# A change to a kernel

A Trainium2 kernel in Tile for eight cores. Each change is traced through the code before it is run; then its result is given, and at the end why.

## The inputs

From the reference program:

~~~python
kernel_name = 'mk_xattn_ffn_d1_seqx_r4_cef4a8'
~~~

The reference program's inputs, by name, type and shape, before any split over the cores:

~~~text
x: bfloat16 [16, 256, 512]
ctx_2048: bfloat16 [16, 256, 512]
L0_xattn_Wq: bfloat16 [256, 256]
L0_xattn_bq: bfloat16 [256]
L0_xattn_Wk: bfloat16 [256, 256]
L0_xattn_bk: bfloat16 [256]
L0_xattn_Wv: bfloat16 [256, 256]
L0_xattn_bv: bfloat16 [256]
L0_xattn_Wo: bfloat16 [256, 256]
L0_xattn_bo: bfloat16 [256]
L0_ffn_A: bfloat16 [8, 64, 512]
L0_ffn_B: bfloat16 [8, 512, 64]
L0_ffn_Wr: bfloat16 [8, 512]
L0_ffn_br: bfloat16 [8]
~~~

## The kernel

This version passes the check below.

~~~python
from concourse import bass, masks, mybir
from concourse.libnrt import ArmIdentity
from concourse.kernels.custom_comms.operand import get_peer_info
F32 = mybir.dt.float32
BF16 = mybir.dt.bfloat16
AF = mybir.ActivationFunctionType
ALU = mybir.AluOpType
ET = mybir.EngineType
N_ARMS = 512
SAFE_SCORE = 60.0
def input_shard_spec():
    sh = (("core_a", "core_b", "hbm"), None, None)
    return {"x": sh, "ctx_2048": sh}
def arm_routes():
    ids = [ArmIdentity(k, n=N_ARMS) for k in range(N_ARMS)]
    pa_of = {(a.node_id_4, a.logical): a.pa for a in ids}
    routes = {}
    for a in ids:
        base = a.logical - a.logical % 8
        dst = pa_of[(a.node_id_4, base)]
        peer = get_peer_info(a.pa, dst)
        counts = []
        for r in range(1, 8):
            counts.append(get_peer_info(pa_of[(a.node_id_4, base + r)], dst).peer_dma_mask.bit_count())
        routes[int(a)] = (a.logical % 8, peer, counts)
    return routes
def kernel(tc, ins, outs):
    nc = tc.nc
    x, ctx = ins["x"], ins["ctx_2048"]
    out = outs[0]
    out_v = out[:, :, :].rearrange("(r b) (c p) t -> b c p r t", b=2, p=128)
    routes = arm_routes()
    with (
        tc.sbuf_pool(name="const", bufs=1) as cp,
        tc.sbuf_pool(name="work", bufs=2) as wp,
        tc.sbuf_pool(name="pexp", bufs=6) as pp,
        tc.psum_pool(name="ps", bufs=1) as ps_all,
    ):
        recv = [[cp.tile([128, 8, 512], BF16, name=f"recv{b}{c}") for c in range(2)] for b in range(2)]
        x_sb = [cp.tile([128, 2, 512], BF16, name=f"x{b}") for b in range(2)]
        c_sb = [cp.tile([128, 2, 512], BF16, name=f"c{b}") for b in range(2)]
        w_n = {n: cp.tile([128, 2, 256], BF16, name=f"wn_{n}") for n in "qkvo"}
        a_n = cp.tile([128, 4, 512], BF16, name="a_n")
        b_n = cp.tile([128, 4, 8, 64], BF16, name="b_n")
        wr_n = cp.tile([8, 512], BF16, name="wr_n")
        rows = {n: cp.tile([1, 256], BF16, name=f"row_{n}") for n in "qkvo"}
        row_br = cp.tile([1, 8], BF16, name="row_br")
        def ld(eng, dst, src):
            eng.dma_start(out=dst, in_=src)
        def wsrc(n):
            return ins[f"L0_xattn_W{n}"][:, :].rearrange("(j p) c -> p j c", p=128)
        def csrc(t, b):
            return t[b, :, :].rearrange("(j p) t -> p j t", p=128)
        def row(n):
            return ins[f"L0_xattn_b{n}"][:].rearrange("(a c) -> a c", a=1)
        ld(nc.sync, x_sb[0][:, 0], csrc(x, 0)[:, 0])
        ld(nc.scalar, x_sb[0][:, 1], csrc(x, 0)[:, 1])
        ld(nc.sync, w_n["k"][:], wsrc("k"))
        ld(nc.scalar, w_n["q"][:], wsrc("q"))
        ld(nc.sync, c_sb[0][:], csrc(ctx, 0))
        ld(nc.sync, rows["k"][:], row("k"))
        ld(nc.sync, rows["q"][:], row("q"))
        ld(nc.sync, w_n["v"][:], wsrc("v"))
        ld(nc.sync, c_sb[1][:], csrc(ctx, 1))
        ld(nc.sync, x_sb[1][:], csrc(x, 1))
        ld(nc.sync, w_n["o"][:], wsrc("o"))
        for n in "vo":
            ld(nc.sync, rows[n][:], row(n))
        ld(nc.sync, a_n[:], ins["L0_ffn_A"][:, :, :].rearrange("e r d -> (e r) d").rearrange("(k p) d -> p k d", p=128))
        ld(nc.sync, wr_n[:], ins["L0_ffn_Wr"][:, :])
        ld(nc.sync, row_br[:], ins["L0_ffn_br"][:].rearrange("(a c) -> a c", a=1))
        bsrc = ins["L0_ffn_B"][:, :, :].rearrange("e (k p) r -> k p e r", p=128)
        for k in range(4):
            ld(nc.sync, b_n[:, k], bsrc[k])
        warm = cp.tile([128, 512], BF16, name="warm")
        nc.vector.memset(warm[:], 0.0)
        one_row = cp.tile([1, 128], BF16, name="one_row")
        nc.vector.memset(one_row[:], 1.0)
        neg_half = cp.tile([128, 2], F32, name="neg_half")
        nc.vector.memset(neg_half[:], -0.5)
        ident = cp.tile([128, 128], BF16, name="ident")
        masks.make_identity(nc, ident[:])
        head_mask = cp.tile([128, 8], F32, name="head_mask")
        nc.gpsimd.memset(head_mask[:], 1.0)
        nc.gpsimd.affine_select(out=head_mask[:], in_=head_mask[:], compare_op=ALU.is_ge, fill=0.0,
                                base=0, pattern=[[-16, 8]], channel_multiplier=1)
        nc.gpsimd.affine_select(out=head_mask[:], in_=head_mask[:], compare_op=ALU.is_ge, fill=0.0,
                                base=15, pattern=[[16, 8]], channel_multiplier=-1)
        iota8 = cp.tile([128, 8], F32, name="iota8")
        nc.gpsimd.iota(iota8[:], pattern=[[1, 8]], base=0, channel_multiplier=0, allow_small_or_imprecise_dtypes=True)
        wT = {n: cp.tile([128, 2, 256], BF16, name=f"wT_{n}") for n in "qkvo"}
        aT = cp.tile([128, 4, 512], BF16, name="aT")
        bT = cp.tile([128, 4, 512], BF16, name="bT")
        wrT = cp.tile([128, 4, 8], BF16, name="wrT")
        bias_all = cp.tile([128, 2, 2], F32, name="bias_all")
        bias_qk = {"k": bias_all[:, 0], "q": bias_all[:, 1]}
        bv_col = cp.tile([128, 2], BF16, name="bv_col")
        bo_col = cp.tile([128, 2], F32, name="bo_col")
        br_bc = cp.tile([128, 8], F32, name="br_bc")
        v_sb = [cp.tile([128, 4, 16, 17], BF16, name=f"v{b}") for b in range(2)]
        for b in range(2):
            nc.gpsimd.memset(v_sb[b][:, :, :, 16:17], 1.0)
        kz = [cp.tile([128, 8, 512], BF16, name=f"kz{b}") for b in range(2)]
        q_sb = [cp.tile([128, 2, 512], BF16, name=f"q{b}") for b in range(2)]
        k_sb = [cp.tile([128, 2, 512], BF16, name=f"k{b}") for b in range(2)]
        head_mask_b = cp.tile([128, 8], BF16, name="head_mask_b")
        nc.gpsimd.tensor_copy(head_mask_b[:], head_mask[:])
        pair_mask = cp.tile([128, 4], F32, name="pair_mask")
        nc.gpsimd.tensor_tensor(pair_mask[:], head_mask[:, 0:4], head_mask[:, 4:8], ALU.add)
        xn1 = [cp.tile([128, 2, 512], BF16, name=f"xn{b}") for b in range(2)]
        o_sb = [[cp.tile([128, 512], BF16, name=f"osb{b}{c}") for c in range(2)] for b in range(2)]
        attnT = [[cp.tile([128, 512], BF16, name=f"attnT{b}{g}") for g in range(2)] for b in range(2)]
        def bank(i, shape, dt=F32):
            key = "_".join(str(v) for v in shape)
            return ps_all.tile(shape, dt, name=f"bank{i}_{key}_{'f' if dt == F32 else 'b'}", offset=2048 * i)
        def m_ps(shape, dt=F32):
            return bank(7, shape, dt)
        def o_psum(shape, dt=F32):
            return bank(6, shape, dt)
        def dummy(ps, n):
            for _ in range(n):
                nc.tensor.matmul(ps, warm[:, 0:128], warm[:, 0:ps.shape[1]], start=True, stop=True)
        def prep_w(n, eng, bk=7):
            ps = bank(bk, [128, 2, 256], BF16)
            for cc in range(2):
                for oc in range(2):
                    nc.tensor.transpose(ps[:, cc, oc * 128:(oc + 1) * 128], w_n[n][:, oc, cc * 128:(cc + 1) * 128], ident[:])
            eng(wT[n][:], ps[:])
        def prep_bias(bk):
            ps = bank(bk, [128, 2, 2])
            for i, n in enumerate("kq"):
                for g in range(2):
                    nc.tensor.matmul(ps[:, i, g:g + 1], rows[n][:, g * 128:(g + 1) * 128], one_row[:, 0:1], start=True, stop=True)
            nc.scalar.copy(bias_all[:], ps[:])
        def prep_bo():
            ps = m_ps([128, 2])
            for g in range(2):
                sl = slice(g * 128, (g + 1) * 128)
                nc.tensor.matmul(ps[:, g:g + 1], rows["o"][:, sl], one_row[:, 0:1], start=True, stop=False)
                for cc in range(2):
                    nc.tensor.matmul(ps[:, g:g + 1], wT["o"][:, cc, sl], bv_col[:, cc:cc + 1], start=False, stop=cc == 1)
            nc.vector.tensor_copy(bo_col[:], ps[:])
        def prep_a(dc0):
            ps = m_ps([128, 2, 512], BF16)
            for i in range(2):
                for k in range(4):
                    nc.tensor.transpose(ps[:, i, k * 128:(k + 1) * 128], a_n[:, k, (dc0 + i) * 128:(dc0 + i + 1) * 128], ident[:])
            nc.vector.tensor_copy(aT[:, dc0:dc0 + 2], ps[:])
        def prep_b(ec0):
            ps = m_ps([128, 2, 512], BF16)
            for i in range(2):
                for k in range(4):
                    nc.tensor.transpose(ps[:, i, k * 128:(k + 1) * 128],
                                        b_n[:, k, 2 * (ec0 + i):2 * (ec0 + i) + 2, :].rearrange("p e r -> p (e r)"), ident[:])
            nc.vector.tensor_copy(bT[:, ec0:ec0 + 2], ps[:])
        def prep_small():
            ps = m_ps([128, 48])
            for g in range(2):
                nc.tensor.matmul(ps[:, g:g + 1], rows["v"][:, g * 128:(g + 1) * 128], one_row[:, 0:1], start=True, stop=True)
            nc.tensor.matmul(ps[:, 8:16], one_row[:], row_br[:], start=True, stop=True)
            for dc in range(4):
                nc.tensor.matmul(ps[:, 16 + 8 * dc:24 + 8 * dc], wr_n[:, dc * 128:(dc + 1) * 128], ident[0:8, 0:8], start=True, stop=True)
            nc.vector.tensor_copy(wrT[:], ps[:, 16:48].rearrange("p (c e) -> p c e", e=8))
            nc.vector.tensor_copy(br_bc[:], ps[:, 8:16])
            nc.vector.tensor_copy(bv_col[:], ps[:, 0:2])
        def rstd(mv, n):
            r = wp.tile([128, n], F32, name=f"rstd{n}")
            nc.vector.tensor_scalar(r[:], mv[:, :, 1], 1e-5, None, ALU.add)
            nc.gpsimd.tensor_tensor(r[:], r[:], neg_half[:, 0:n], ALU.pow)
            return r
        ln = {}
        def ln1_bn(b, j):
            if j == 0:
                ln[b] = (wp.tile([128, 2, 6], F32, name="ln_st2"), wp.tile([128, 2, 2], F32, name="ln_mv2"))
            nc.vector.bn_stats(ln[b][0][:, j], x_sb[b][:, j])
        def ln1_aggr(b):
            st6, mv = ln[b]
            for j in range(2):
                nc.vector.bn_aggr(mv[:, j], st6[:, j])
            ln[b] = (mv, rstd(mv, 2))
        def ln1_apply(b, js=(0, 1)):
            mv, r = ln[b]
            for j in js:
                nc.vector.tensor_scalar(xn1[b][:, j], x_sb[b][:, j], mv[:, j, 0:1], r[:, j:j + 1], ALU.subtract, ALU.mult)
        def proj_mm(n, b, g, ps, cc):
            src = c_sb[b] if n == "k" else xn1[b]
            nc.tensor.matmul(ps, wT[n][:, cc, g * 128:(g + 1) * 128], src[:, cc], start=cc == 0, stop=cc == 1)
        def proj(n, b, g):
            src = c_sb[b] if n == "k" else xn1[b]
            dst = (k_sb if n == "k" else q_sb)[b][:, g]
            ps = m_ps([128, 512])
            for cc in range(2):
                proj_mm(n, b, g, ps[:], cc)
            nc.vector.tensor_scalar(dst, ps[:], bias_qk[n][:, g:g + 1], None, ALU.add)
        def mk_kz(b, g, js, eng):
            for j in js:
                eng.tensor_scalar(kz[b][:, 4 * g + j], k_sb[b][:, g], pair_mask[:, j:j + 1], 0.0, ALU.mult, ALU.add)
        def proj_v(b, ss, bk=7):
            n = len(ss)
            ps = bank(bk, [128, n, 256])
            for i, s in enumerate(ss):
                for cc in range(2):
                    nc.tensor.matmul(ps[:, i], c_sb[b][:, cc, s * 128:(s + 1) * 128], wT["v"][:, cc], start=cc == 0, stop=cc == 1)
            for i, s in enumerate(ss):
                nc.vector.tensor_copy(v_sb[b][:, s, :, 0:16], ps[:, i].rearrange("p (h k) -> p h k", k=16))
        tiles = [(b, g, j, c) for b in range(2) for g in range(2) for j in range(4) for c in range(4)]
        st = {}
        def emit_qk(i):
            b, g, j, c = tiles[i]
            ps = bank(2 * (i % 3), [128, 2, 512])
            for half in range(2):
                rows_ = slice(64 * half, 64 * half + 64)
                nc.tensor.matmul(ps[:, half], kz[b][rows_, 4 * g + j, c * 128:(c + 1) * 128], q_sb[b][rows_, g], start=True, stop=True)
            return ps
        def emit_exp(ps):
            pt = pp.tile([128, 2, 512], BF16, name="p_exp")
            nc.scalar.activation(pt[:], ps[:], AF.Exp, scale=0.25)
            return pt
        def emit_pv(i, pt):
            b, g, j, c = tiles[i]
            jl = j % 2
            if jl == 0 and c == 0:
                st["o"] = o_psum([128, 4, 2, 2, 17])
            o_ps = st["o"]
            for half in range(2):
                for t in range(4):
                    nc.tensor.matmul(o_ps[:, t, jl, half], pt[:, half, t * 128:(t + 1) * 128], v_sb[b][:, c, 8 * g + 4 * half + j],
                                     start=(jl == 0 and c == 0 and half == 0 and t == 0),
                                     stop=(jl == 1 and c == 3 and half == 1 and t == 3), skip_group_check=True)
            if c == 3:
                if j == 0:
                    st["an"] = st["an", b, g] = wp.tile([128, 4, 2, 4, 16], BF16, name="attn_n")
                if i == len(tiles) - 5:
                    divide(st["an"], o_ps, j, [0])
                elif i == len(tiles) - 1:
                    divide(st["an"], o_ps, j - 1, [1])
                elif i == 31:
                    later.append(lambda: divide(st["an"], o_ps, j - 1, [0, 1]))
                elif jl == 1:
                    src = wp.tile([128, 4, 2, 2, 17], F32, name="o_raw")
                    nc.vector.tensor_copy(src[:], o_ps[:])
                    an = st["an"]
                    later.append(lambda: divide(an, src, j - 1, [0, 1], nc.gpsimd))
        later = []
        def divide(an, src, j0, jls, eng=nc.vector):
            n = len(jls)
            rd = wp.tile([128, 4, n, 2], F32, name=f"rden{n}")
            nc.vector.reciprocal(rd[:], src[:, :, jls[0]:jls[0] + n, :, 16])
            for jl in jls:
                eng.tensor_tensor(an[:, :, :, j0 + jl], src[:, :, jl, :, 0:16],
                                        rd[:, :, jl - jls[0]].unsqueeze(3).to_broadcast([128, 4, 2, 16]), ALU.mult)
        def attn_T(ps, ts, an):
            for k, t in enumerate(ts):
                nc.tensor.transpose(ps[:, k * 128:(k + 1) * 128], an[:, t].rearrange("p a h k -> p (a h k)"), ident[:])
        def attn_T_job(b, g):
            ps = m_ps([128, 512], BF16)
            attn_T(ps, range(4), st["an", b, g])
            nc.vector.tensor_copy(attnT[b][g][:], ps[:])
        sq = [cp.tile([128, 4, 512], BF16, name=f"sq{b}") for b in range(2)]
        nrm = [cp.tile([128, 2], BF16, name=f"nrm{b}") for b in range(2)]
        safe = [cp.tile([1, 1], mybir.dt.int32, name=f"safe{b}") for b in range(2)]
        safe_reg = {}
        def squares(b):
            for g in range(2):
                nc.gpsimd.tensor_tensor(sq[b][:, g], k_sb[b][:, g], k_sb[b][:, g], ALU.mult)
                nc.gpsimd.tensor_tensor(sq[b][:, 2 + g], q_sb[b][:, g], q_sb[b][:, g], ALU.mult)
        def norms(b):
            ps = m_ps([128, 2, 2, 4, 8])
            for i in range(4):
                for t in range(4):
                    nc.tensor.matmul(ps[:, i // 2, i % 2, t], sq[b][:, i, t * 128:(t + 1) * 128], head_mask_b[:], start=True, stop=True)
            nc.vector.tensor_reduce(nrm[b][:], ps[:].rearrange("p i g t h -> p i (g t h)"), mybir.AxisListType.X, ALU.max)
        def bound(b):
            ps = m_ps([1, 2, 128])
            for i in range(2):
                nc.tensor.matmul(ps[:, i], nrm[b][:, i:i + 1], ident[:], start=True, stop=True)
            top = wp.tile([1, 2], F32, name="top")
            nc.vector.tensor_reduce(top[:], ps[:], mybir.AxisListType.X, ALU.max)
            prod = wp.tile([1, 1], F32, name="prod")
            nc.vector.tensor_tensor(prod[:], top[:, 0:1], top[:, 1:2], ALU.mult)
            nc.vector.tensor_scalar(safe[b][:], prod[:], 16.0 * SAFE_SCORE * SAFE_SCORE, None, ALU.is_le)
        def load_safe(b):
            safe_reg[b] = nc.values_load(safe[b][0:1, 0:1], min_val=0, max_val=1,
                                         skip_runtime_bounds_check_because="a comparison writes only 0 or 1")
        def redo_attention(b):
            with tc.If(safe_reg[b] == 0):
                for g in range(2):
                    an = wp.tile([128, 4, 8, 16], BF16, name="an_safe")
                    with tc.For_i(0, 8, 1) as h, tc.For_i(0, 4, 1) as t:
                        kh = wp.tile([128, 512], BF16, name="kh_safe")
                        nc.vector.tensor_scalar(kh[:], k_sb[b][:, g], head_mask[:, bass.ds(h, 1)], None, ALU.mult)
                        ps = m_ps([128, 512])
                        nc.tensor.matmul(ps[:], q_sb[b][:, g, bass.ds(t * 128, 128)], kh[:], start=True, stop=True)
                        sc = wp.tile([128, 512], F32, name="sc_safe")
                        nc.vector.tensor_copy(sc[:], ps[:])
                        mx = wp.tile([128, 1], F32, name="mx_safe")
                        nc.vector.tensor_reduce(mx[:], sc[:], mybir.AxisListType.X, ALU.max)
                        nc.vector.tensor_scalar(mx[:], mx[:], -0.25, None, ALU.mult)
                        p = wp.tile([128, 512], BF16, name="p_safe")
                        nc.scalar.activation(p[:], sc[:], AF.Exp, bias=mx[:], scale=0.25)
                        pst = m_ps([128, 512], BF16)
                        for c in range(4):
                            nc.tensor.transpose(pst[:, c * 128:(c + 1) * 128], p[:, c * 128:(c + 1) * 128], ident[:])
                        pT = wp.tile([128, 512], BF16, name="pT_safe")
                        nc.vector.tensor_copy(pT[:], pst[:])
                        po = m_ps([128, 17])
                        for c in range(4):
                            nc.tensor.matmul(po[:], pT[:, c * 128:(c + 1) * 128], v_sb[b][:, c, bass.ds(h + 8 * g, 1), :].rearrange("p a k -> p (a k)"),
                                             start=c == 0, stop=c == 3)
                        rd = wp.tile([128, 1], F32, name="rd_safe")
                        nc.vector.reciprocal(rd[:], po[:, 16:17])
                        nc.vector.tensor_scalar(an[:, bass.ds(t, 1), bass.ds(h, 1), :].rearrange("p a b k -> p (a b k)"), po[:, 0:16], rd[:], None, ALU.mult)
                    ps = m_ps([128, 512], BF16)
                    for c in range(4):
                        nc.tensor.transpose(ps[:, c * 128:(c + 1) * 128], an[:, c].rearrange("p h k -> p (h k)"), ident[:])
                    nc.vector.tensor_copy(attnT[b][g][:], ps[:])
        T = [[dict() for _ in range(2)] for _ in range(2)]
        def wo_mm(b, oc, g, ps, start):
            nc.tensor.matmul(ps, wT["o"][:, g, oc * 128:(oc + 1) * 128], attnT[b][g][:], start=start, stop=g == 1)
        def ln2_stats(d, src):
            st6 = wp.tile([128, 1, 6], F32, name="ln_st1")
            mv = wp.tile([128, 1, 2], F32, name="ln_mv1")
            nc.vector.bn_stats(st6[:, 0], src)
            nc.vector.bn_aggr(mv[:, 0], st6[:, 0])
            d["mv"] = mv
        def xc_T(d, ps, dcs):
            for k, dc in enumerate(dcs):
                nc.tensor.transpose(ps[:, k * 128:(k + 1) * 128], d["xc"][:, dc * 128:(dc + 1) * 128], ident[:])
            if "xT" not in d:
                d["xT"] = wp.tile([128, 512], BF16, name="xT")
        def logits(d, ps):
            logits_mm(d, ps)
            logits_evac(d, ps)
            argmax(d)
        def logits_mm(d, ps):
            for dc in range(4):
                nc.tensor.matmul(ps, d["xT"][:, dc * 128:(dc + 1) * 128], wrT[:, dc], start=dc == 0, stop=dc == 3)
        def logits_evac(d, ps):
            d["lg"] = wp.tile([128, 8], F32, name="lg")
            nc.vector.scalar_tensor_tensor(d["lg"][:], ps, d["r"][:], br_bc[:], ALU.mult, ALU.add)
        def argmax(d):
            lg = d["lg"]
            mx = wp.tile([128, 8], F32, name="mx")
            nc.vector.max(mx[:], lg[:])
            ix = wp.tile([128, 8], mybir.dt.uint32, name="ix")
            nc.vector.max_index(ix[:], mx[:], lg[:])
            d["oh"] = wp.tile([128, 8], F32, name="oh")
            nc.vector.tensor_scalar(d["oh"][:], iota8[:], ix[:, 0:1], None, ALU.is_equal)
            nmx = wp.tile([128, 1], F32, name="nmx")
            nc.vector.tensor_scalar(nmx[:], mx[:, 0:1], -1.0, None, ALU.mult)
            d["nmx"] = nmx
        def weight(d):
            ex = wp.tile([128, 8], F32, name="ex")
            sm = wp.tile([128, 1], F32, name="sm")
            nc.scalar.activation(ex[:], d["lg"][:], AF.Exp, bias=d["nmx"][:], accum_out=sm[:])
            d["sm"] = sm
        def weight2(d):
            w = wp.tile([128, 1], F32, name="wgt")
            nc.vector.reciprocal(w[:], d["sm"][:])
            nc.vector.tensor_scalar(w[:], w[:], d["r"][:], 1.0 / 64.0, ALU.mult, ALU.mult)
            d["w"] = w
        def a_mm(d, ps, half, dcs):
            for dc in dcs:
                nc.tensor.matmul(ps, d["xT"][:, dc * 128:(dc + 1) * 128], aT[:, dc, 256 * half:256 * half + 256],
                                 start=dc == 0, stop=dc == 3)
        def mask_h(d, ps, half):
            if "hm" not in d:
                d["hm"] = wp.tile([128, 512], BF16, name="hm")
                d["hT"] = wp.tile([128, 512], BF16, name="hT")
            nc.vector.tensor_tensor(d["hm"][:, 256 * half:256 * half + 256].rearrange("p (e r) -> p e r", r=64),
                                    ps.rearrange("p (e r) -> p e r", r=64),
                                    d["oh"][:, 4 * half:4 * half + 4].unsqueeze(2).to_broadcast([128, 4, 64]), ALU.mult)
        def hm_T(d, ps, ecs):
            for k, ec in enumerate(ecs):
                nc.tensor.transpose(ps[:, k * 128:(k + 1) * 128], d["hm"][:, ec * 128:(ec + 1) * 128], ident[:])
        def y_mm(d, ps, cs, ecs):
            for ec in ecs:
                nc.tensor.matmul(ps, d["hT"][:, ec * 128:(ec + 1) * 128], bT[:, ec, cs], start=ec == 0, stop=ec == 3)
        def final(d, b, oc, ps, cs):
            nc.vector.scalar_tensor_tensor(o_sb[b][oc][:, cs], ps, d["w"][:], d["x2"][:, cs], ALU.mult, ALU.add)
        HALF = [slice(0, 256), slice(256, 512)]
        FULL = slice(0, 512)
        def t0_wo(oc):
            d = T[0][oc]
            ps = m_ps([128, 512])
            for g in range(2):
                wo_mm(0, oc, g, ps[:], g == 0)
            d["x2"] = wp.tile([128, 512], F32, name="x2")
            nc.vector.scalar_tensor_tensor(d["x2"][:], ps[:], bo_col[:, oc:oc + 1], x_sb[0][:, oc], ALU.add, ALU.add)
            ln2_stats(d, d["x2"][:])
            d["r"] = rstd(d["mv"], 1)
            if oc == 0:
                t0_xc(oc)
        def t0_xc(oc):
            d = T[0][oc]
            d["xc"] = wp.tile([128, 512], BF16, name="xc")
            nc.vector.tensor_scalar(d["xc"][:], d["x2"][:], d["mv"][:, 0, 0:1], None, ALU.subtract)
        def t0_T(oc):
            d = T[0][oc]
            ps = m_ps([128, 512], BF16)
            xc_T(d, ps, range(4))
            nc.vector.tensor_copy(d["xT"][:], ps[:])
        def t0_lg():
            ps = m_ps([128, 2, 8])
            for oc in range(2):
                logits_mm(T[0][oc], ps[:, oc])
            for oc in range(2):
                logits_evac(T[0][oc], ps[:, oc])
        def t0_a(oc, part):
            d = T[0][oc]
            if part == 0:
                d["psh"] = m_ps([128, 2, 256])
            for dc in (2 * part, 2 * part + 1):
                nc.tensor.matmul(d["psh"][:], d["xT"][:, dc * 128:(dc + 1) * 128], aT[:, dc], start=dc == 0, stop=dc == 3)
            if part == 1:
                for half in range(2):
                    mask_h(d, d["psh"][:, half], half)
        def t0_hT(oc):
            d = T[0][oc]
            ps = m_ps([128, 512], BF16)
            hm_T(d, ps, range(4))
            nc.vector.tensor_copy(d["hT"][:], ps[:])
        def t0_y(oc, part):
            d = T[0][oc]
            if part == 0:
                d["psy"] = m_ps([128, 512])
            y_mm(d, d["psy"][:], FULL, range(2 * part, 2 * part + 2))
            if part == 1:
                weight2(d)
                final(d, 0, oc, d["psy"][:], FULL)
        def arms():
            for arm in tc.SwitchCoreId([ET.Pool, ET.SP], n=N_ARMS):
                yield routes[int(arm)]
        def remote(cc, peer, b, c, rank, sem):
            cc.remote_dma(recv[b][c][:, rank], o_sb[b][c][:], remote_sem=sem, pid=peer.peer_pid,
                          routing_id=peer.peer_routing_id, dma_engine_mask=peer.peer_dma_mask)
        GROUPS = [[[1], [2], [4], [5, 6], [3], [7]], [[1, 2], [4, 5, 6], [3, 7]]]
        def send_mid(cc, b, c, sem, entry=False):
            rv = recv[b][c]
            for rank, peer, masks_of in arms():
                if rank == 0:
                    if entry:
                        cc.wait_entry_barrier(synchronizes=[rv[:]])
                    nc.sync.dma_start(out=out_v[b, c][:, 0], in_=o_sb[b][c][:])
                    cc.wait_inc(sem, sum(masks_of), acquire=[rv[:]])
                    nc.sync.dma_start(out=out_v[b, c][:, 1:8], in_=rv[:, 1:8])
                else:
                    remote(cc, peer, b, c, rank, sem)
        def send_last(cc, b, sems):
            sem = {}
            for c in range(2):
                for g in GROUPS[c]:
                    for r in g:
                        sem[c, r] = sems[c * 6 + GROUPS[c].index(g)]
            for rank, peer, masks_of in arms():
                if rank == 0:
                    def own(c):
                        nc.sync.dma_start(out=out_v[b, c][:, 0], in_=o_sb[b][c][:])
                    def rest(c, gs):
                        rv = recv[b][c]
                        for g in gs:
                            sl = slice(g[0], g[-1] + 1, g[-1] - g[-2] if len(g) > 1 else 1)
                            cc.wait_inc(sem[c, g[0]], sum(masks_of[r - 1] for r in g), acquire=[rv[:, sl]])
                            nc.sync.dma_start(out=out_v[b, c][:, sl], in_=rv[:, sl])
                    own(0)
                    rest(0, GROUPS[0][:5])
                    own(1)
                    rest(0, GROUPS[0][5:])
                    rest(1, GROUPS[1])
                else:
                    for c in range(2):
                        remote(cc, peer, b, c, rank, sem[c, rank])
        shared = [recv[b][c][:] for b in range(2) for c in range(2)]
        with (
            tc.collective(replica_groups=[list(range(8))], shared_outs=shared, sems=11) as cc,
            tc.manual_schedule(engines={ET.PE, ET.Activation, ET.DVE, ET.Pool, ET.SP}),
        ):
            sems = cc.sems
            dps = o_psum([128, 512])
            dummy(dps[:], 5)
            ln1_bn(0, 0)
            ln1_bn(0, 1)
            ln1_aggr(0)
            prep_w("k", nc.scalar.copy, 7)
            prep_w("q", nc.scalar.copy, 5)
            dummy(dps[:], 1)
            prep_bias(3)
            kps = bank(4, [128, 512])
            for c2 in range(2):
                proj_mm("k", 0, 0, kps[:], c2)
            ln1_apply(0)
            nc.vector.tensor_scalar(kz[0][:, 0], kps[:], bias_qk["k"][:, 0:1], pair_mask[:, 0:1], ALU.add, ALU.mult)
            prep_w("v", nc.scalar.copy, 7)
            dummy(dps[:], 1)
            qps = [bank(2, [128, 256]), bank(3, [128, 256])]
            for i in range(2):
                for c2 in range(2):
                    nc.tensor.matmul(qps[i][:], wT["q"][:, c2, 0:128], xn1[0][:, c2, i * 256:(i + 1) * 256], start=c2 == 0, stop=c2 == 1)
            nc.vector.tensor_scalar(q_sb[0][:, 0, 0:256], qps[0][:], bias_qk["q"][:, 0:1], None, ALU.add)
            nc.scalar.activation(q_sb[0][:, 0, 256:512], qps[1][:], AF.Identity, bias=bias_qk["q"][:, 0:1])
            nc.scalar.activation(k_sb[0][:, 0], kps[:], AF.Identity, bias=bias_qk["k"][:, 0:1])
            mk_kz(0, 0, range(1, 4), nc.gpsimd)
            proj_v(0, [0], 5)
            proj_v(0, [1], 6)
            L = lambda f, *a: (lambda: f(*a))
            post, last = [], []
            mid = {
                0: [L(proj_v, 0, [2, 3])], 1: [L(proj, "k", 0, 1), L(mk_kz, 0, 1, range(4), nc.gpsimd)], 2: [L(proj, "q", 0, 1), L(squares, 0)],
                3: [L(prep_a, 0)], 4: [L(prep_w, "o", nc.vector.tensor_copy)],
                5: [L(proj, "k", 1, 0), L(ln1_bn, 1, 0)],
                6: [L(proj, "k", 1, 1), L(ln1_bn, 1, 1), L(ln1_aggr, 1), L(mk_kz, 1, 0, range(4), nc.gpsimd), L(mk_kz, 1, 1, range(4), nc.gpsimd)],
                7: [L(prep_a, 2), L(ln1_apply, 1)], 8: [L(norms, 0)], 9: [L(proj, "q", 1, 0)],
                10: [L(proj, "q", 1, 1), L(squares, 1)], 11: [L(proj_v, 1, [0, 1])], 12: [L(attn_T_job, 0, 0)],
                13: [L(proj_v, 1, [2, 3])], 14: [L(prep_b, 0)], 15: [L(prep_b, 2)],
                16: [L(norms, 1)], 17: [L(attn_T_job, 0, 1)],
                18: [L(redo_attention, 0), L(t0_wo, 0)], 19: [L(t0_wo, 1)], 20: [L(t0_T, 0), L(post.append, L(t0_xc, 1))], 21: [L(t0_T, 1)],
                22: [L(post.append, L(t0_a, 0, 0)), L(post.append, L(argmax, T[0][0]))], 23: [L(t0_a, 0, 1), L(weight, T[0][0])],
                24: [L(t0_hT, 0)], 25: [L(t0_y, 0, 0), L(argmax, T[0][1])],
                26: [L(t0_y, 0, 1), L(weight, T[0][1]), L(send_mid, cc, 0, 0, sems[0], True)],
                27: [L(t0_a, 1, 0)], 28: [L(t0_a, 1, 1)], 29: [L(t0_hT, 1)],
                30: [L(t0_y, 1, 0)], 31: [L(t0_y, 1, 1), L(send_mid, cc, 0, 1, sems[1])],
            }
            pre = {
                3: [prep_small], 12: [L(bound, 0)], 15: [L(load_safe, 0)], 16: [prep_bo], 22: [t0_lg], 27: [L(bound, 1)],
                29: [L(attn_T_job, 1, 0)],
            }
            n = len(tiles)
            pts = {}
            for m in range(n // 2):
                for i in (2 * m, 2 * m + 1):
                    pts[i] = emit_exp(emit_qk(i))
                for job in pre.pop(m, []):
                    job()
                if m:
                    emit_pv(2 * m - 2, pts.pop(2 * m - 2))
                for job in mid.pop(m, []):
                    job()
                if m:
                    emit_pv(2 * m - 1, pts.pop(2 * m - 1))
                now, last = last, list(later)
                later.clear()
                if m == 16:
                    now, last = now + last, []
                for job in now + post:
                    job()
                post.clear()
            for job in last:
                job()
            jobs = {**mid, **pre}
            assert not jobs, jobs
            load_safe(1)
            D = T[1]
            def x_wo(oc):
                D[oc]["ps"] = bank(2 + oc, [128, 512])
                nc.tensor.matmul(D[oc]["ps"][:], ident[:], x_sb[1][:, oc], start=True, stop=False)
                wo_mm(1, oc, 0, D[oc]["ps"][:], False)
            x_wo(0)
            emit_pv(n - 2, pts[n - 2])
            emit_pv(n - 1, pts[n - 1])
            x_wo(1)
            dps = bank(5, [128, 512])
            ah = [bank(7, [128, 256], BF16), bank(4, [128, 256], BF16)]
            for i in range(2):
                attn_T(ah[i], range(2 * i, 2 * i + 2), st["an", 1, 1])
            nc.scalar.copy(attnT[1][1][:, 0:256], ah[0][:])
            nc.vector.tensor_copy(attnT[1][1][:, 256:512], ah[1][:])
            dummy(dps[:], 1)
            redo_attention(1)
            for oc in range(2):
                wo_mm(1, oc, 1, D[oc]["ps"][:], False)
            dummy(dps[:], 4)
            for oc in range(2):
                d = D[oc]
                ln2_stats(d, d["ps"][:])
                nm = wp.tile([128, 1], F32, name="nmean")
                nc.vector.tensor_scalar(nm[:], d["mv"][:, 0, 0:1], -1.0, None, ALU.mult)
                d["r"] = rstd(d["mv"], 1)
                d["xc"] = wp.tile([128, 512], BF16, name="xc")
                nc.scalar.activation(d["xc"][:], d["ps"][:], AF.Identity, bias=nm[:])
            def x2_evac(oc):
                d = D[oc]
                d["x2"] = wp.tile([128, 512], F32, name="x2")
                nc.scalar.activation(d["x2"][:], d["ps"][:], AF.Identity, bias=bo_col[:, oc:oc + 1])
            x2_evac(0)
            ta = [[0, 1], [4, 7]]
            def trans(oc):
                for i in range(2):
                    ps = bank(ta[oc][i], [128, 256], BF16)
                    xc_T(D[oc], ps, range(2 * i, 2 * i + 2))
                    (nc.vector.tensor_copy, nc.scalar.copy)[oc](D[oc]["xT"][:, HALF[i]], ps[:])
            trans(0)
            dummy(dps[:], 1)
            lps = bank(6, [128, 8])
            logits(D[0], lps[:])
            psh = [[bank(5, [128, 256]), bank(0, [128, 256])], [None, None]]
            for i in range(2):
                a_mm(D[0], psh[0][i][:], i, range(4))
                mask_h(D[0], psh[0][i][:], i)
            weight(D[0])
            trans(1)
            for i in range(2):
                ha = bank(1 + i, [128, 256], BF16)
                hm_T(D[0], ha, range(2 * i, 2 * i + 2))
                (nc.scalar.copy, nc.vector.tensor_copy)[i](D[0]["hT"][:, HALF[i]], ha[:])
            lps = bank(6, [128, 8])
            logits(D[1], lps[:])
            psh[1] = [bank(4, [128, 256]), bank(7, [128, 256])]
            a_mm(D[1], psh[1][0][:], 0, range(4))
            x2_evac(1)
            weight(D[1])
            psy = [bank(6, [128, 512]), bank(5, [128, 512])]
            y_mm(D[0], psy[0][:], FULL, range(4))
            weight2(D[0])
            mask_h(D[1], psh[1][0][:], 0)
            final(D[0], 1, 0, psy[0][:], FULL)
            a_mm(D[1], psh[1][1][:], 1, range(4))
            mask_h(D[1], psh[1][1][:], 1)
            for i in range(2):
                ha = bank((0, 3)[i], [128, 256], BF16)
                hm_T(D[1], ha, range(2 * i, 2 * i + 2))
                nc.scalar.copy(D[1]["hT"][:, HALF[i]], ha[:])
            y_mm(D[1], psy[1][:], FULL, range(4))
            weight2(D[1])
            final(D[1], 1, 1, psy[1][:], FULL)
            send_last(cc, 1, sems[2:11])
~~~

## The check

Each version is built for the chip and then run in the instruction-level simulator with its race detector on. The run must end, and the outputs must be finite and agree with the reference within bounds. A version can fail by a data race, a semaphore race, a deadlock, NaN or inf, wrong values, a read of memory that it has not written, or a refusal by the build. The simulator fills memory that was never written with NaN and refuses most reads of bytes that still belong to an earlier tile. Tile gives a tile its slot at its first write; tiles of one tag take their slots in the order in which the code first writes them, while other ready work may be reordered; a deadlock over slots is found when the kernel is built. The race detector takes semaphore waits and drains, with what follows from them, as order. Queue order serves between TensorE's matmuls and transposes, except in the row-tile case below; on another engine it does not order a compute instruction's write after an earlier compute instruction's read, whatever the distance. It also counts as data races, when nothing orders them, two engines on one PSUM bank and 32-partition quadrant, reads included; two matmuls from different row tiles of one tiling mode into one bank and quadrant; and two Pool instructions in which different Q7 cores both read or both write the same 16 partitions, the cores being counted from each operand's start partition. A wait on an engine's compute instruction covers its earlier compute instructions. Most reads of SBUF or PSUM bytes last written under another tensor's name are refused, padding included.

## Change 1, to the kernel above

~~~diff
--- before.py
+++ after.py
@@ -89,9 +89,11 @@
         iota8 = cp.tile([128, 8], F32, name="iota8")
         nc.gpsimd.iota(iota8[:], pattern=[[1, 8]], base=0, channel_multiplier=0, allow_small_or_imprecise_dtypes=True)
         wT = {n: cp.tile([128, 2, 256], BF16, name=f"wT_{n}") for n in "qkvo"}
-        aT = cp.tile([128, 4, 512], BF16, name="aT")
+        aT = cp.tile([128, 4, 520], BF16, name="aT")
+        xT1 = cp.tile([128, 2, 512], BF16, name="xT1")
+        hx_sb = cp.tile([128, 2, 512], BF16, name="hx_sb")
+        gT = [cp.tile([128, 520], BF16, name=f"gT{g}") for g in range(2)]
         bT = cp.tile([128, 4, 512], BF16, name="bT")
-        wrT = cp.tile([128, 4, 8], BF16, name="wrT")
         bias_all = cp.tile([128, 2, 2], F32, name="bias_all")
         bias_qk = {"k": bias_all[:, 0], "q": bias_all[:, 1]}
         bv_col = cp.tile([128, 2], BF16, name="bv_col")
@@ -140,12 +142,40 @@
                 for cc in range(2):
                     nc.tensor.matmul(ps[:, g:g + 1], wT["o"][:, cc, sl], bv_col[:, cc:cc + 1], start=False, stop=cc == 1)
             nc.vector.tensor_copy(bo_col[:], ps[:])
+        def center(ap, k):
+            p = ap.shape[0]
+            st6 = wp.tile([p, 6], F32, name=f"ctr_st{p}")
+            mv = wp.tile([p, 2], F32, name=f"ctr_mv{p}")
+            nc.vector.bn_stats(st6[:], ap)
+            nc.vector.bn_aggr(mv[:], st6[:])
+            nc.vector.tensor_scalar(ap, ap, mv[:, 0:1], None, ALU.subtract)
+        def prep_x1():
+            ps = m_ps([128, 2, 512], BF16)
+            for oc in range(2):
+                for k in range(4):
+                    nc.tensor.transpose(ps[:, oc, k * 128:(k + 1) * 128], x_sb[1][:, oc, k * 128:(k + 1) * 128], ident[:])
+            nc.vector.tensor_copy(xT1[:], ps[:])
+        def hx(oc, half):
+            ps = m_ps([128, 256])
+            sl = slice(256 * half, 256 * half + 256)
+            for k in range(4):
+                nc.tensor.matmul(ps[:], xT1[:, oc, k * 128:(k + 1) * 128], aT[:, k, sl], start=k == 0, stop=k == 3)
+            nc.vector.tensor_copy(hx_sb[:, oc, sl], ps[:])
+        def g_mm(an, ps, cols):
+            for k in range(4):
+                nc.tensor.matmul(ps, an[:, k].rearrange("p a h k -> p (a h k)"), aT[:, k, cols], start=k == 0, stop=k == 3)
+        G_COLS = [slice(256, 520), slice(0, 256)]
+        def g0_job(part):
+            sl = G_COLS[part]
+            ps = m_ps([128, sl.stop - sl.start])
+            g_mm(st["an", 1, 0], ps[:], sl)
+            nc.vector.tensor_copy(gT[0][:, sl], ps[:])
         def prep_a(dc0):
             ps = m_ps([128, 2, 512], BF16)
             for i in range(2):
                 for k in range(4):
                     nc.tensor.transpose(ps[:, i, k * 128:(k + 1) * 128], a_n[:, k, (dc0 + i) * 128:(dc0 + i + 1) * 128], ident[:])
-            nc.vector.tensor_copy(aT[:, dc0:dc0 + 2], ps[:])
+            nc.vector.tensor_copy(aT[:, dc0:dc0 + 2, 0:512], ps[:])
         def prep_b(ec0):
             ps = m_ps([128, 2, 512], BF16)
             for i in range(2):
@@ -160,7 +190,7 @@
             nc.tensor.matmul(ps[:, 8:16], one_row[:], row_br[:], start=True, stop=True)
             for dc in range(4):
                 nc.tensor.matmul(ps[:, 16 + 8 * dc:24 + 8 * dc], wr_n[:, dc * 128:(dc + 1) * 128], ident[0:8, 0:8], start=True, stop=True)
-            nc.vector.tensor_copy(wrT[:], ps[:, 16:48].rearrange("p (c e) -> p c e", e=8))
+            nc.vector.tensor_copy(aT[:, :, 512:520], ps[:, 16:48].rearrange("p (c e) -> p c e", e=8))
             nc.vector.tensor_copy(br_bc[:], ps[:, 8:16])
             nc.vector.tensor_copy(bv_col[:], ps[:, 0:2])
         def rstd(mv, n):
@@ -285,7 +315,7 @@
         def redo_attention(b):
             with tc.If(safe_reg[b] == 0):
                 for g in range(2):
-                    an = wp.tile([128, 4, 8, 16], BF16, name="an_safe")
+                    an = st["an", b, g][:].rearrange("p t a j k -> p t (a j) k")
                     with tc.For_i(0, 8, 1) as h, tc.For_i(0, 4, 1) as t:
                         kh = wp.tile([128, 512], BF16, name="kh_safe")
                         nc.vector.tensor_scalar(kh[:], k_sb[b][:, g], head_mask[:, bass.ds(h, 1)], None, ALU.mult)
@@ -314,6 +344,12 @@
                     for c in range(4):
                         nc.tensor.transpose(ps[:, c * 128:(c + 1) * 128], an[:, c].rearrange("p h k -> p (h k)"), ident[:])
                     nc.vector.tensor_copy(attnT[b][g][:], ps[:])
+                if b:
+                    for part in range(2):
+                        g0_job(part)
+                    start_x2(0)
+                    start_x2(1)
+                    start_h()
         T = [[dict() for _ in range(2)] for _ in range(2)]
         def wo_mm(b, oc, g, ps, start):
             nc.tensor.matmul(ps, wT["o"][:, g, oc * 128:(oc + 1) * 128], attnT[b][g][:], start=start, stop=g == 1)
@@ -334,7 +370,7 @@
             argmax(d)
         def logits_mm(d, ps):
             for dc in range(4):
-                nc.tensor.matmul(ps, d["xT"][:, dc * 128:(dc + 1) * 128], wrT[:, dc], start=dc == 0, stop=dc == 3)
+                nc.tensor.matmul(ps, d["xT"][:, dc * 128:(dc + 1) * 128], aT[:, dc, 512:520], start=dc == 0, stop=dc == 3)
         def logits_evac(d, ps):
             d["lg"] = wp.tile([128, 8], F32, name="lg")
             nc.vector.scalar_tensor_tensor(d["lg"][:], ps, d["r"][:], br_bc[:], ALU.mult, ALU.add)
@@ -373,11 +409,30 @@
         def hm_T(d, ps, ecs):
             for k, ec in enumerate(ecs):
                 nc.tensor.transpose(ps[:, k * 128:(k + 1) * 128], d["hm"][:, ec * 128:(ec + 1) * 128], ident[:])
-        def y_mm(d, ps, cs, ecs):
+        def y_mm(d, ps, cs, ecs, first=True, last=True):
             for ec in ecs:
-                nc.tensor.matmul(ps, d["hT"][:, ec * 128:(ec + 1) * 128], bT[:, ec, cs], start=ec == 0, stop=ec == 3)
+                nc.tensor.matmul(ps, d["hT"][:, ec * 128:(ec + 1) * 128], bT[:, ec, cs], start=ec == ecs[0] and first, stop=ec == ecs[-1] and last)
         def final(d, b, oc, ps, cs):
             nc.vector.scalar_tensor_tensor(o_sb[b][oc][:, cs], ps, d["w"][:], d["x2"][:, cs], ALU.mult, ALU.add)
+        D = T[1]
+        def start_x2(oc):
+            if "ps" not in D[oc]:
+                D[oc]["ps"] = bank(2 + oc, [128, 512])
+            nc.tensor.matmul(D[oc]["ps"][:], ident[:], x_sb[1][:, oc], start=True, stop=False)
+            wo_mm(1, oc, 0, D[oc]["ps"][:], False)
+        def start_h():
+            if "lps" not in st:
+                st["lps"] = bank(0, [128, 2, 8])
+                for oc in range(2):
+                    D[oc]["psh"] = bank(4 + oc, [128, 2, 256])
+            for oc in range(2):
+                psh = D[oc]["psh"][:].rearrange("p a r -> p (a r)")
+                wo = wT["o"][:, 0, oc * 128:(oc + 1) * 128]
+                nc.tensor.matmul(psh, ident[:], hx_sb[:, oc], start=True, stop=False, skip_group_check=True)
+                nc.tensor.matmul(psh, wo, gT[0][:, 0:512], start=False, stop=False, skip_group_check=True)
+                for k in range(4):
+                    nc.tensor.matmul(st["lps"][:, oc], xT1[:, oc, k * 128:(k + 1) * 128], aT[:, k, 512:520], start=oc == 0 and k == 0, stop=False, skip_group_check=True)
+                nc.tensor.matmul(st["lps"][:, oc], wo, gT[0][:, 512:520], start=False, stop=False, skip_group_check=True)
         HALF = [slice(0, 256), slice(256, 512)]
         FULL = slice(0, 512)
         def t0_wo(oc):
@@ -411,7 +466,7 @@
             if part == 0:
                 d["psh"] = m_ps([128, 2, 256])
             for dc in (2 * part, 2 * part + 1):
-                nc.tensor.matmul(d["psh"][:], d["xT"][:, dc * 128:(dc + 1) * 128], aT[:, dc], start=dc == 0, stop=dc == 3)
+                nc.tensor.matmul(d["psh"][:], d["xT"][:, dc * 128:(dc + 1) * 128], aT[:, dc, 0:512], start=dc == 0, stop=dc == 3)
             if part == 1:
                 for half in range(2):
                     mask_h(d, d["psh"][:, half], half)
@@ -424,7 +479,7 @@
             d = T[0][oc]
             if part == 0:
                 d["psy"] = m_ps([128, 512])
-            y_mm(d, d["psy"][:], FULL, range(2 * part, 2 * part + 2))
+            y_mm(d, d["psy"][:], FULL, range(2 * part, 2 * part + 2), part == 0, part == 1)
             if part == 1:
                 weight2(d)
                 final(d, 0, oc, d["psy"][:], FULL)
@@ -505,13 +560,13 @@
             L = lambda f, *a: (lambda: f(*a))
             post, last = [], []
             mid = {
-                0: [L(proj_v, 0, [2, 3])], 1: [L(proj, "k", 0, 1), L(mk_kz, 0, 1, range(4), nc.gpsimd)], 2: [L(proj, "q", 0, 1), L(squares, 0)],
-                3: [L(prep_a, 0)], 4: [L(prep_w, "o", nc.vector.tensor_copy)],
+                0: [L(proj_v, 0, [2, 3])], 1: [L(post.append, L(center, a_n[:, 0], 0)), L(post.append, L(center, wr_n[:], 4)), L(proj, "k", 0, 1), L(mk_kz, 0, 1, range(4), nc.gpsimd)], 2: [L(post.append, L(center, a_n[:, 1], 1)), L(proj, "q", 0, 1), L(squares, 0)],
+                3: [L(post.append, L(center, a_n[:, 2], 2)), prep_x1], 4: [L(post.append, L(center, a_n[:, 3], 3)), L(prep_w, "o", nc.vector.tensor_copy)],
                 5: [L(proj, "k", 1, 0), L(ln1_bn, 1, 0)],
                 6: [L(proj, "k", 1, 1), L(ln1_bn, 1, 1), L(ln1_aggr, 1), L(mk_kz, 1, 0, range(4), nc.gpsimd), L(mk_kz, 1, 1, range(4), nc.gpsimd)],
-                7: [L(prep_a, 2), L(ln1_apply, 1)], 8: [L(norms, 0)], 9: [L(proj, "q", 1, 0)],
+                7: [L(prep_b, 0), L(ln1_apply, 1)], 8: [L(norms, 0)], 9: [L(proj, "q", 1, 0)],
                 10: [L(proj, "q", 1, 1), L(squares, 1)], 11: [L(proj_v, 1, [0, 1])], 12: [L(attn_T_job, 0, 0)],
-                13: [L(proj_v, 1, [2, 3])], 14: [L(prep_b, 0)], 15: [L(prep_b, 2)],
+                13: [L(proj_v, 1, [2, 3])], 14: [L(prep_b, 2)], 15: [L(hx, 0, 0)],
                 16: [L(norms, 1)], 17: [L(attn_T_job, 0, 1)],
                 18: [L(redo_attention, 0), L(t0_wo, 0)], 19: [L(t0_wo, 1)], 20: [L(t0_T, 0), L(post.append, L(t0_xc, 1))], 21: [L(t0_T, 1)],
                 22: [L(post.append, L(t0_a, 0, 0)), L(post.append, L(argmax, T[0][0]))], 23: [L(t0_a, 0, 1), L(weight, T[0][0])],
@@ -521,8 +576,9 @@
                 30: [L(t0_y, 1, 0)], 31: [L(t0_y, 1, 1), L(send_mid, cc, 0, 1, sems[1])],
             }
             pre = {
-                3: [prep_small], 12: [L(bound, 0)], 15: [L(load_safe, 0)], 16: [prep_bo], 22: [t0_lg], 27: [L(bound, 1)],
-                29: [L(attn_T_job, 1, 0)],
+                3: [prep_small], 8: [L(prep_a, 0)], 12: [L(bound, 0), L(prep_a, 2)], 15: [L(load_safe, 0)], 16: [prep_bo, L(hx, 0, 1)],
+                17: [L(hx, 1, 0)], 18: [L(hx, 1, 1)], 22: [t0_lg], 27: [L(bound, 1), L(attn_T_job, 1, 0)],
+                29: [L(g0_job, 0)], 30: [L(g0_job, 1)],
             }
             n = len(tiles)
             pts = {}
@@ -549,77 +605,58 @@
             jobs = {**mid, **pre}
             assert not jobs, jobs
             load_safe(1)
-            D = T[1]
-            def x_wo(oc):
-                D[oc]["ps"] = bank(2 + oc, [128, 512])
-                nc.tensor.matmul(D[oc]["ps"][:], ident[:], x_sb[1][:, oc], start=True, stop=False)
-                wo_mm(1, oc, 0, D[oc]["ps"][:], False)
-            x_wo(0)
             emit_pv(n - 2, pts[n - 2])
+            start_x2(0)
+            start_x2(1)
             emit_pv(n - 1, pts[n - 1])
-            x_wo(1)
-            dps = bank(5, [128, 512])
-            ah = [bank(7, [128, 256], BF16), bank(4, [128, 256], BF16)]
+            start_h()
+            redo_attention(1)
+            ah = [bank(1, [128, 256], BF16), bank(7, [128, 256], BF16)]
             for i in range(2):
                 attn_T(ah[i], range(2 * i, 2 * i + 2), st["an", 1, 1])
             nc.scalar.copy(attnT[1][1][:, 0:256], ah[0][:])
             nc.vector.tensor_copy(attnT[1][1][:, 256:512], ah[1][:])
-            dummy(dps[:], 1)
-            redo_attention(1)
+            gps = [bank(6, [128, 264]), bank(7, [128, 256])]
+            g_mm(st["an", 1, 1], gps[0][:], G_COLS[0])
+            nc.scalar.copy(gT[1][:, G_COLS[0]], gps[0][:])
             for oc in range(2):
                 wo_mm(1, oc, 1, D[oc]["ps"][:], False)
-            dummy(dps[:], 4)
+            g_mm(st["an", 1, 1], gps[1][:], G_COLS[1])
+            nc.scalar.copy(gT[1][:, G_COLS[1]], gps[1][:])
             for oc in range(2):
                 d = D[oc]
                 ln2_stats(d, d["ps"][:])
-                nm = wp.tile([128, 1], F32, name="nmean")
-                nc.vector.tensor_scalar(nm[:], d["mv"][:, 0, 0:1], -1.0, None, ALU.mult)
                 d["r"] = rstd(d["mv"], 1)
-                d["xc"] = wp.tile([128, 512], BF16, name="xc")
-                nc.scalar.activation(d["xc"][:], d["ps"][:], AF.Identity, bias=nm[:])
-            def x2_evac(oc):
+            for oc in range(2):
                 d = D[oc]
                 d["x2"] = wp.tile([128, 512], F32, name="x2")
                 nc.scalar.activation(d["x2"][:], d["ps"][:], AF.Identity, bias=bo_col[:, oc:oc + 1])
-            x2_evac(0)
-            ta = [[0, 1], [4, 7]]
-            def trans(oc):
-                for i in range(2):
-                    ps = bank(ta[oc][i], [128, 256], BF16)
-                    xc_T(D[oc], ps, range(2 * i, 2 * i + 2))
-                    (nc.vector.tensor_copy, nc.scalar.copy)[oc](D[oc]["xT"][:, HALF[i]], ps[:])
-            trans(0)
-            dummy(dps[:], 1)
-            lps = bank(6, [128, 8])
-            logits(D[0], lps[:])
-            psh = [[bank(5, [128, 256]), bank(0, [128, 256])], [None, None]]
-            for i in range(2):
-                a_mm(D[0], psh[0][i][:], i, range(4))
-                mask_h(D[0], psh[0][i][:], i)
-            weight(D[0])
-            trans(1)
-            for i in range(2):
-                ha = bank(1 + i, [128, 256], BF16)
-                hm_T(D[0], ha, range(2 * i, 2 * i + 2))
-                (nc.scalar.copy, nc.vector.tensor_copy)[i](D[0]["hT"][:, HALF[i]], ha[:])
-            lps = bank(6, [128, 8])
-            logits(D[1], lps[:])
-            psh[1] = [bank(4, [128, 256]), bank(7, [128, 256])]
-            a_mm(D[1], psh[1][0][:], 0, range(4))
-            x2_evac(1)
-            weight(D[1])
-            psy = [bank(6, [128, 512]), bank(5, [128, 512])]
-            y_mm(D[0], psy[0][:], FULL, range(4))
-            weight2(D[0])
-            mask_h(D[1], psh[1][0][:], 0)
-            final(D[0], 1, 0, psy[0][:], FULL)
-            a_mm(D[1], psh[1][1][:], 1, range(4))
-            mask_h(D[1], psh[1][1][:], 1)
-            for i in range(2):
-                ha = bank((0, 3)[i], [128, 256], BF16)
-                hm_T(D[1], ha, range(2 * i, 2 * i + 2))
-                nc.scalar.copy(D[1]["hT"][:, HALF[i]], ha[:])
-            y_mm(D[1], psy[1][:], FULL, range(4))
+            wo = [wT["o"][:, 1, oc * 128:(oc + 1) * 128] for oc in range(2)]
+            for half in (1, 0):
+                for oc in range(2):
+                    if half:
+                        nc.tensor.matmul(st["lps"][:, oc], wo[oc], gT[1][:, 512:520], start=False, stop=True, skip_group_check=True)
+                    nc.tensor.matmul(D[oc]["psh"][:, half], wo[oc], gT[1][:, HALF[half]], start=False, stop=half == 0, skip_group_check=True)
+            wps = bank(6, [128, 512])
+            dummy(wps[:], 4)
+            for oc in range(2):
+                d = D[oc]
+                logits_evac(d, st["lps"][:, oc])
+                argmax(d)
+                for half in (1, 0):
+                    mask_h(d, d["psh"][:, half], half)
+                weight(d)
+                hb = [[1, 7], [2, 3]][oc]
+                psy = bank((6, 4)[oc], [128, 512])
+                if oc:
+                    weight2(D[0])
+                    final(D[0], 1, 0, D[0]["psy"][:], FULL)
+                for half in (1, 0):
+                    ha = bank(hb[half], [128, 256], BF16)
+                    hm_T(d, ha, range(2 * half, 2 * half + 2))
+                    nc.scalar.copy(d["hT"][:, HALF[half]], ha[:])
+                y_mm(d, psy[:], FULL, (2, 3, 0, 1))
+                d["psy"] = psy
             weight2(D[1])
-            final(D[1], 1, 1, psy[1][:], FULL)
+            final(D[1], 1, 1, D[1]["psy"][:], FULL)
             send_last(cc, 1, sems[2:11])
~~~

### Trace

1. Diff, in order.
 - `aT` grows to `[128, 4, 520]`. New `const` tiles are `xT1`, `hx_sb` and `gT[0..1]`. `wrT` goes.
 - New helpers: `center` (tags `ctr_st128/8`, `ctr_mv128/8`), `prep_x1`, `hx`, `g_mm`, `g0_job`, all on bank 7.
 - `prep_a` writes columns 0:512 of `aT`; `prep_small` writes columns 512:520.
 - `redo_attention` writes into `st["an", b, g]` instead of `an_safe`. For b=1 it repeats `g0_job`, `start_x2` and `start_h`.
 - `logits_mm` and `t0_a` slice `aT`; `y_mm` takes `first`/`last`.
 - `start_x2` uses banks 2 and 3; `start_h` uses banks 0, 4 and 5.
 - The job tables are rearranged.
 - The tail is rewritten over banks 0 to 7. `send_last` is unchanged.

2. Algebra. Does dropping `xc` for batch 1 keep the value? `center` subtracts each row's mean over the 512 free elements of `a_n[:, k]` (rows are (e r), free is d) and of `wr_n`. Each row of A then sums to zero over d, so x2·A equals (x2 − mean)·A. `bo_col` is constant along d for each partition and cancels too. Attention enters as Wo·(attn·A): `g_mm` takes `an[:, k]` `[128 t, 128 chan]` as stationary and `aT[:, k, cols]` with t on partitions, giving `[chan, cols]`. `wT["o"][:, g, oc]` then contracts chan. `hx` gives x·A the same way from `xT1`. Batch 0 uses centred x with centred A, which is the same product. The extra bf16 roundings match in size those already taken on `xc`. Values agree.

3. Who writes `aT` before its readers? `center` of `wr_n` and `a_n[:, 0]` run in `post` at m=1, `a_n[:, 1..3]` at m=2, 3, 4. `prep_small` runs at pre 3, after `wr_n` is centred. `prep_a(0)` is at pre 8 and `prep_a(2)` at pre 12, after all four. `hx(0,0)` at mid 15 reads all four dc. `t0_lg` at 22 reads 512:520. `prep_b(0)` and `prep_b(2)` come at 7 and 14, `t0_y` at 25. All written first.

4. Does `center` in place race? `bn_stats` reads `ap`, `bn_aggr` depends on `st6`, and `tensor_scalar` depends on `mv`, so the write follows a chain of waited dependences. The VectorE operands are bf16 with an fp32 `[P,1]` scalar, as in `ln1_apply`. Closed.

5. Bank 7 holds. Does an added job cut into an open tile?
 - `t0_a(0,0)` opens `psh` in `post` of m=22 and `t0_a(0,1)` is the first bank 7 job of m=23, with no pre 23.
 - `t0_y(0,·)` spans 25–26 with no pre 26.
 - `t0_a(1,·)` spans 27–28: `bound` and `attn_T_job(1,0)` come in pre 27, before it opens.
 - `g0_job(0)` at pre 29 comes after the masks of 28; `g0_job(1)` at pre 30 precedes `t0_y(1,0)`, and there is no pre 31.
No hold is cut.

6. `attn_n` has two slots and four tiles. `redo_attention(0)` at mid 18 now touches (0,0) and (0,1), which lengthens their lives. `emit_pv(35)` comes after it and only calls `tile()` for (1,0). The first write is the divide made at i=39, m=20, run a pass later. (1,1) is first written after i=55, m=28. Both old tiles are finished by m=18. Tile (1,0) lives to the last redo, with no fifth tile wanting its slot. No cycle forms.

7. Is (1,0) complete at 27? i=47 is emitted at m=24, its divide is queued to `last` and runs at the end of m=25. `attn_T_job(1,0)` at pre 27 and `g0_job` at 29 follow. For (0,1), the i=31 divide runs at once through the `m == 16` branch. Complete.

8. The redo view: `"p t a j k -> p t (a j) k"` merges contiguous dims, and head h is 4a+j, which agrees with `8 * g + 4 * half + j` in `emit_pv`. The branch for b=1 rewrites `gT[0]`, both `ps` tiles, `psh` and `lps` from the start. After it, `attn_T` and `g_mm` read (1,1), whichever version stands. The restart of an unfinished `start_x2` group clears bits and overwrites, so it adds nothing twice. Whether a builder check objects to that restart, the printed lines do not show.

9. Tail banks. `emit_qk(61)`, `(62)`, `(63)` used 2–3, 4–5 and 0–1. `start_x2` takes 2 and 3 after exp 61; `start_h` takes 0, 4 and 5 after exps 63 and 62. `ah` takes 1 and 7, `gps` 6 and 7. Bank 6 is free after the last `divide` read, bank 7 after the `ah[1]` copy. `wps` and `psy[0]` share 6 in order. In the oc loop `ha` takes 7 then 1, later 3 then 2, which are `D` `ps` banks already read by `ln2_stats` and the x2 activation. `psy` of oc=1 takes bank 4 after both masks of `D[0]`. Every reuse has earlier accesses for Tile to wait on.

10. Accumulation bits. `lps` holds two groups in one bank, with `start=oc == 0 and k == 0`. The Trainium skill's PSUM page says that a `first_mm` matmul clears the bank's bits and a later unflagged matmul overwrites where the bit is clear. So oc=1, k=0 overwrites columns 8:16 and the rest add. `psh` starts once over all 512 columns, then `gT[0]` and the two `gT[1]` halves add. `y_mm(..., (2, 3, 0, 1))` starts at ec=2 and stops at ec=1; batch 0 starts at part 0, ec=0 and stops at part 1, ec=3. Right.

11. Bank collisions. In the tail VectorE `bn_stats` and ScalarE x2 both read `D[oc]["ps"]` with no data edge between them. Would they meet in one bank? It is one tensor, and Tile serialises two engines on one bank of one tensor, as `kps` already needs. `lps` in bank 0 has only VectorE readers, after all matmuls. `gT[1]` is written 256:520 then 0:256 by ScalarE before its readers. No unordered pair appears.

12. Tail slots. `x2`, `rstd1`, `lg`, `oh`, `hm`, `hT` and `sm` each had two batch 0 tiles, finished by mid 31; the two batch 1 tiles follow. `final(D[0])` at oc=1 needs `D[0]["psy"]`, set and issued in iteration 0. No engine waits on later work of its own queue.

13. Weighing: no fault was met. The riskiest new access is the redo write into `st["an", b, g]`, closed by the (1,0) tile being first written only after the m=18 redo. The remaining doubts are the restarted `start_x2` group and the added bf16 rounding ahead of the argmax. The forecast is a pass.

Verdict before the run: it passes the check (chance of passing: 80 in 100).

### Result

The version passed the check.

## Why change 1 passed

A near version deadlocked:

~~~text
concourse.bass_interp.DeadlockException: Deadlock detected!
Tile bank7_128_512_b_2239 (needed by I-2240, InstMatmult from kernel.py::284) is waiting for a slot of tag 'offset=14336 bytes=2048 bufs=1 align_bytes=32' of pool 'ps' (bufs=1); all of that tag's slots are held by bank7_128_2_256_f_2218.
If the tiles on a line above must be live at the same time, raise bufs= for their tag or give some of them another tag.
If tiles on the same bytes must be live at the same time, give one of them other bytes, for example with offset= or a larger ring window.
[cut]
~~~

From that version to this one:

~~~diff
--- before.py
+++ after.py
@@ -432,5 +432,5 @@
                 nc.tensor.matmul(psh, wo, gT[0][:, 0:512], start=False, stop=False, skip_group_check=True)
                 for k in range(4):
-                    nc.tensor.matmul(st["lps"][:, oc], xT1[:, oc, k * 128:(k + 1) * 128], aT[:, k, 512:520], start=k == 0, stop=False, skip_group_check=True)
+                    nc.tensor.matmul(st["lps"][:, oc], xT1[:, oc, k * 128:(k + 1) * 128], aT[:, k, 512:520], start=oc == 0 and k == 0, stop=False, skip_group_check=True)
                 nc.tensor.matmul(st["lps"][:, oc], wo, gT[0][:, 512:520], start=False, stop=False, skip_group_check=True)
         HALF = [slice(0, 256), slice(256, 512)]
@@ -578,5 +578,5 @@
             pre = {
                 3: [prep_small], 8: [L(prep_a, 0)], 12: [L(bound, 0), L(prep_a, 2)], 15: [L(load_safe, 0)], 16: [prep_bo, L(hx, 0, 1)],
-                17: [L(hx, 1, 0)], 18: [L(hx, 1, 1)], 22: [t0_lg], 27: [L(bound, 1)], 28: [L(attn_T_job, 1, 0)],
+                17: [L(hx, 1, 0)], 18: [L(hx, 1, 1)], 22: [t0_lg], 27: [L(bound, 1), L(attn_T_job, 1, 0)],
                 29: [L(g0_job, 0)], 30: [L(g0_job, 1)],
             }
~~~

The easiest place to break is bank 7, which has one slot that every `m_ps` job shares. `t0_a(1, 0)` opens `d["psh"] = m_ps([128, 2, 256])` in mid 27, and `t0_a(1, 1)` adds its last matmuls and reads it in mid 28. Any bank 7 job between them needs a slot that `psh` still holds, while `psh` cannot be released until work placed later in the fixed order.

The near version had `28: [L(attn_T_job, 1, 0)]` in `pre`. Pre 28 runs after mid 27 and before mid 28, so `ps = m_ps([128, 512], BF16)` asked for the slot inside that hold. The message fits: `bank7_128_512_b_2239`, a bf16 `[128, 512]` tile, waits on `bank7_128_2_256_f_2218`, the fp32 `[128, 2, 256]` shape of `psh`. Here `27: [L(bound, 1), L(attn_T_job, 1, 0)]` puts the transpose before `psh` opens. The rule comes from the message: tiles of one tag with bufs=1 cannot be live together.

The other differing line, `start=oc == 0 and k == 0`, concerns values. By the PSUM skill page, a second `first_mm` clears the whole bank's bits, so with `start=k == 0` the later `gT[1]` matmul for oc=0 would overwrite the first group's `lps` partial sum instead of adding. The near build stopped at the deadlock, so that effect is not run.

On a chip. No chip run of this version is shown, and a pass in the simulator leaves that open.

The trace in hindsight. The forecast was right. Step 5 decided it: it ran the bank 7 holds and placed `attn_T_job(1,0)` in pre 27, "before it opens", which is the point on which the near version failed. Step 10 independently closed the shared `lps` bank with the correct flag rule.

Step 1 is false in "all on bank 7": `center` touches no PSUM, and `g_mm` writes the bank it is given, which is bank 6 for `gps[0]` in the tail. Step 9 lists that bank rightly, so nothing turned on the slip.

The pass settles step 8's doubt about restarting the `start_x2` group for the build, and step 13's doubt about rounding for the checked inputs.

To carry over. When jobs move in a fixed schedule around a one-slot PSUM bank, list each tile held open across two jobs and check that no other job on that bank falls between them. When two accumulation groups are open at once in one bank and quadrant, check that of their matmuls at most the first carries the start flag.
